# A change to a kernel

A Trainium2 kernel in raw Bass. Each change is traced through the code before it is run; then its result is given, and at the end why.

## The inputs

From the reference program:

~~~python
kernel_name = 'mk_xattn_ffn_d2_seqx_r8_80cbb8'
~~~

The reference program's inputs, by name, type and shape:

~~~text
x: float32 [32, 64, 256]
ctx_2048: float32 [32, 64, 256]
mask_BxS2_ik0: int32 [32, 64]
L0_xattn_Wq: float32 [256, 256]
L0_xattn_Wg: float32 [256, 256]
L0_xattn_bg: float32 [256]
L0_xattn_Wkv: float32 [512, 256]
L0_xattn_Wo: float32 [256, 256]
L0_ffn_gate_w: float32 [8, 256]
L0_ffn_w_gate: float32 [8, 128, 256]
L0_ffn_w_up: float32 [8, 128, 256]
L0_ffn_w_down: float32 [8, 256, 128]
L0_ffn_sh_gate: float32 [256, 256]
L0_ffn_sh_up: float32 [256, 256]
L0_ffn_sh_down: float32 [256, 256]
L0_ffn_se_gate_w: float32 [1, 256]
L1_xattn_Wq: float32 [256, 256]
L1_xattn_bq: float32 [256]
L1_xattn_Wk: float32 [256, 256]
L1_xattn_bk: float32 [256]
L1_xattn_Wv: float32 [256, 256]
L1_xattn_bv: float32 [256]
L1_xattn_Wo: float32 [256, 256]
L1_xattn_bo: float32 [256]
L1_xattn_ln_gamma: float32 [256]
L1_xattn_ln_beta: float32 [256]
L1_xattn_residual_scale: float32 []
L1_ffn_W0: float32 [1024, 256]
L1_ffn_bias0: float32 [1024]
L1_ffn_W1: float32 [256, 1024]
L1_ffn_bias1: float32 [256]
~~~

## The kernel

This version passes the check below. Parts that the changes do not touch are left out, as marked.

~~~python
from contextlib import ExitStack
import numpy as np
import concourse.bass as bass
from concourse import mybir
F32 = mybir.dt.float32
F32R = mybir.dt.float32r
F16 = mybir.dt.float16
I32 = mybir.dt.int32
U32 = mybir.dt.uint32
ALU = mybir.AluOpType
ACT = mybir.ActivationFunctionType
AXIS = mybir.AxisListType
# ... lines 13 to 15 left out
TILES = TOKENS // P
# ... lines 17 to 56 left out
FFN_USED = KC * W1_COLS + (EXPERTS + SH // P) * D
FFN_CHUNK = -(-FFN_USED // TILES // 2) * 2
FFN_COLS = FFN_CHUNK * TILES
# ... lines 60 to 64 left out
L1_CHUNK = L1_COLS // TILES
# ... lines 66 to 70 left out
X_T, X_Q, X_O, X_C, X_S = 0, 3, 4, 5, (6, 1)
X_K, X_V = (7, 2), (6, 1)
M_T, M_H, M_O = 5, (1, 2, 3, 6), 7
class Slot:
# ... lines 75 to 82 left out
    def is_at(self, at):
        return isinstance(self.at, int) and self.at == at
# ... lines 85 to 87 left out
def after(eng, sem, t, back=0, base=0, per=1, extra=0):
    if isinstance(t, int) and t - back < 0:
        if base:
            eng.wait_ge(sem, base)
        return
    eng.wait_ge(sem, t * per + (base + per * (1 - back) + extra))
def build(nc, A, out):
    xs_d = nc.dram_tensor("xs_rows", (XROWS, D), F32, kind="Internal").ap()
    ys_d = nc.dram_tensor("ys_rows", (BLOCKS * P, D), F32, kind="Internal").ap()
    with ExitStack() as ctx:
        def sb(name, shape, dt=F32):
            return ctx.enter_context(nc.sbuf_tensor(name, shape, dt))
        def sem(name):
            return ctx.enter_context(nc.semaphore(name))
        x = sb("x", [P, TILES, D])
        raw = sb("raw", [P, L0_COLS])
# ... lines 104 to 167 left out
                at += n
            assert at <= arena.shape[1], at
            return parts
        def ring(ap):
            return ap.rearrange("p (r n) -> p r n", r=2)
        xTh, xTl, aTh, aTl = map(ring, carve(ar, [512] * 4))
        cTh, cTl = carve(ar, [2048, 1536, 512, 512])[2:]
        cTh, cTl = ring(cTh), ring(cTl)
        (mX,) = map(ring, carve(ar, [1024]))
        (xn,) = map(ring, carve(af, [512]))
        _, ek, rk, eq, rq, kk, qq, thg, ag, vx, smat, az = carve(af, [512] * 9 + [2 * 2 * VC, 4 * 2 * VC, D])
        ek, rk, kk, thg, ag, vx = map(ring, (ek, rk, kk, thg, ag, vx))
        vx = [vx[:, r, :].rearrange("p (c n) -> p c n", c=2) for r in range(2)]
        smat = smat.rearrange("p (r b n) -> p r b n", r=2, b=2)
        xT2h, xT2l = (w[:, 0:KC * TOKENS].rearrange("p (c n) -> p c n", c=KC) for w in (w1h, w1l))
        xn2 = [rows_early[:, i, :] for i in range(6)] + [rows_late[:, i, :] for i in range(2)]
        route_sc = raw[:, 1476:1636].rearrange("p (t n) -> p t n", n=ROUTES)
        top_v = raw[:, 1636:1764].rearrange("p (t n) -> p t n", n=8)
        picks = raw[:, 1764:2020].rearrange("p (k t e) -> p k t e", k=2, e=EXPERTS)
        member = raw[:, 2020:2148].rearrange("p (t e) -> p t e", e=EXPERTS)
        place = raw[:, 2148:2276].rearrange("p (t e) -> p t e", e=EXPERTS)
        picked = raw[:, 2276:2532].rearrange("p (k t e) -> p k t e", k=2, e=EXPERTS)
        _, hid, _, cmp, zeros = carve(af, [512, 3 * 512, 3584, 896, D])
        hid = hid.rearrange("p (r n) -> p r n", r=3)
        cmp = cmp[:, 0:2 * BLOCKS * EXPERTS].rearrange("p (r b e) -> p r b e", r=2, e=EXPERTS)
        hTh, hTl = (w[:, 0:2048].rearrange("p (r m n) -> p r m n", r=2, m=2) for w in (w0h, w0l))
        _, gub, _, xb = carve(af, [512, 512, 1024, 2048])
        xb = xb.rearrange("p (r b n) -> p r b n", r=4, b=2)
        gub = gub.rearrange("p (r b n) -> p r b n", r=2, b=2)
        yb = ring(raw[:, 1024:2048])
        _, bxh, bxl, bhh, _, bhl = carve(ar, [1024, 1024, 1024, 512, 1024, 512])
        bxh, bxl, bhh, bhl = map(ring, (bxh, bxl, bhh, bhl))
        gy = [raw[:, r * 2 * D:(r + 1) * 2 * D].rearrange("p (k n) -> p k n", k=2) for r in range(2)]
        gy += [rows_early[:, 2 * r:2 * r + 2, :] for r in range(3)] + [rows_late[:, :, :]]
        _, pp, cn, _, dl = map(ring, carve(af, [1536, 2048, 512, 1344, 512]))
        dn = carve(af, [5952, 768])[1].rearrange("p (r n) -> p r n", r=3)
        assert 2 * FFN_CHUNK <= 964 and 2532 <= L0_COLS
        qb = raw[:, 1024:2048]
        qb = qb.rearrange("p (r c b j q) -> p r c b j q", r=2, c=KC, b=2, j=2)
        w0h_kept, w0l_kept, wfh0, wfh1, wfh2, wfl0, wfl1, wfl2 = kept
        NKB, NVB = 4 * 2 * P, 4 * PAIRS * PVC
        kb_at = [(wfh0, 0), (wfh0, NKB), (wfh2, 0), (wfh2, NKB), (wfh1, 0), (wfl0, 0), (wfl1, 0), (wfl2, 0)]
        vb_at = [(w0h_kept, 0), (w0h_kept, NVB), (w0l_kept, 0), (w0l_kept, NVB)] + [(w, NKB) for w, _ in kb_at[4:]]
        kb = [w[:, a:a + NKB].rearrange("p (r c b h k) -> p r c b h k", r=2, c=KC, b=2, h=2) for w, a in kb_at]
        vb_flat = [w[:, a:a + NVB] for w, a in vb_at]
        vb = [w.rearrange("p (r b g n) -> p r b g n", r=2, b=2, g=PAIRS) for w in vb_flat]
        ctx_pair = [ctx_raw[:, :, :], ring(af[:, 1024:1536])]
        cT_pair = [(cTh, cTl), (ring(ctx_odd[:, 0:512]), ring(ctx_odd[:, 512:1024])), (aTh, aTl)]
        pp = [pp[:, r, :].rearrange("p (b i n) -> p b i n", b=2, i=2) for r in range(2)]
        mx16 = raw[:, 2048:2304]
        md16, me16, mo = carve(af, [512, 2048, 256, 1024])[1:]
        mx16 = mx16.bitcast(F16).rearrange("p (r n) -> p r n", r=2)
        md16 = md16.bitcast(F16).rearrange("p (r n t) -> p r n t", r=2, n=NFF)
        me16 = me16.bitcast(F16).rearrange("p (k n) -> p k n", k=2)
        mo = mo.rearrange("p (r k n) -> p r k n", r=2, k=2)
        mX = [mX[:, r, :].rearrange("p (c t) -> p c t", c=KC) for r in range(2)]
        mD = [w[:, 0:NFF * 2 * P].rearrange("p (n t) -> p n t", n=NFF) for w in (w0h, w0l)]
        def wmat(h, l, at, k, n):
            return [w[:, at:at + k * n].rearrange("p (k n) -> p k n", k=k) for w in (h, l)]
        kvw, qw, gw, ow = (wmat(w0h, w0l, at, KC, n) for at, n in ((L0_KV, 512), (L0_Q, D), (L0_G, D), (L0_O, D)))
        downs = [w[2] for w in (wfh, wfl)]
        q1w, k1w, v1w, o1w = (wmat(w1h, w1l, at, KC, D) for at in (L1_Q, L1_K, L1_V, L1_O))
        m0w = wmat(w1h, w1l, L1_W0, KC, FF)
# ... lines 231 to 237 stand in the diff
        setup_v, setup_p = sem("setup_vector"), sem("setup_pool")
        w_hi, w_lo = sem("weights_hi"), sem("weights_lo")
        ln_stat, ln_moment, ln_var, ln_rstd = sem("ln_stats"), sem("ln_moments"), sem("ln_var"), sem("ln_rstd")
        a_moments, a_shifted = sem("a_moments"), sem("a_shifted")
        xn_ready, xT_psum, xT_hi, xT_lo = sem("xn_ready"), sem("xT_psum"), sem("xT_hi"), sem("xT_lo")
        ctx_hi, ctx_lo = sem("ctx_hi"), sem("ctx_lo")
        x_done = [sem(f"x_done{i}") for i in range(3)]
        router_in = sem("router_weights_in")
        x_block_in = [sem(f"x_block_in{i}") for i in range(4)]
        y_stored = [sem(f"y_stored{i}") for i in range(2)]
        y_row_in = [sem(f"y_row_in{i}") for i in range(RING)]
        rows_scattered, tails_zeroed = [sem(f"rows_scattered{i}") for i in range(8)], sem("tails_zeroed")
        block = ctx.enter_context(nc.Block())
        def product(out_ap, left, right, first=True, last=True):
            (lh, ll), (rh, rl) = left, right
            nc.tensor.matmul(out_ap, lh, rh, start=first, stop=False)
            nc.tensor.matmul(out_ap, lh, rl, start=False, stop=False)
            return nc.tensor.matmul(out_ap, ll, rh, start=False, stop=last)
        def ln_stats(dve, t):
            dve.wait_ge(x_done[2], t + 1)
            if t < 2:
                dve.wait_ge(S2["x_moments"], 3 * TILES)
            else:
                dve.wait_ge(ln_var, t - 1)
            nc.vector.bn_stats(st[:, t % 2, :], x[:, t, :]).then_inc(ln_stat, 1)
        def ln_aggr(dve, t):
            dve.wait_ge(ln_stat, t + 1)
            nc.vector.bn_aggr(mv[:, t % 2, :], st[:, t % 2, :]).then_inc(ln_moment, 1)
        def ln_rstd_step(pool, t):
            r = t % 2
            pool.wait_ge(ln_moment, t + 1)
            nc.gpsimd.tensor_tensor(ve[:, r:r + 1], mv[:, r, 1:2], eps[:, 0:1], ALU.add).then_inc(ln_var, 1)
            pool.wait_ge(ln_var, t + 1)
            if t >= 2:
                pool.wait_ge(xn_ready, LN_BASE[3] + t - 1)
            nc.gpsimd.tensor_tensor(rstd[:, r:r + 1], ve[:, r:r + 1], mhalf[:, 0:1], ALU.pow).then_inc(ln_rstd, 1)
        def ln_norm(dve, t):
            r = t % 2
            dve.wait_ge(ln_rstd, t + 1)
            if t >= 2:
                dve.wait_ge(xT_psum, LN_BASE[3] + t - 1)
            nc.vector.tensor_scalar(mx16[:, r, :], x[:, t, :], mv[:, r, 0:1], rstd[:, r:r + 1],
                                    ALU.subtract, ALU.mult).then_inc(xn_ready, 1)
        def transpose_x(pe, stage, t, r, bank):
            base = LN_BASE[stage]
            after(pe, xn_ready, t, 0, base)
            after(pe, xT_lo, t, 1, base)
            for c in range(KC):
                last = nc.tensor.transpose(PS[:, bank, c * P:(c + 1) * P], xn[:, r, c * P:(c + 1) * P], ident[:, :])
            last.then_inc(xT_psum, 1)
        def xT_hi_step(act, stage, t, r, bank):
            base = LN_BASE[stage]
            after(act, xT_psum, t, 0, base)
            after(act, xT_lo, t, 2, base)
            nc.scalar.activation(xTh[:, :, r * P:(r + 1) * P], PS[:, bank, 0:D].rearrange("p (c t) -> p c t", c=KC),
                                 ACT.Copy).then_inc(xT_hi, 1)
        def xT_lo_step(dve, stage, t, r, bank):
            after(dve, xT_hi, t, 0, LN_BASE[stage])
            at = slice(r * P, (r + 1) * P)
            nc.vector.tensor_tensor(xTl[:, :, at], PS[:, bank, 0:D].rearrange("p (c t) -> p c t", c=KC),
                                    xTh[:, :, at].bitcast(F32), ALU.subtract).then_inc(xT_lo, 1)
        def xT(r, c):
            return [w[:, c, r * P:(r + 1) * P] for w in (xTh, xTl)]
# ... lines 301 to 308 left out
        def in_ring(eng, sems, t, r, before=0):
            eng.wait_ge(sems[r], t * 8 + (16 - 8 * r + 16 * before))
        def ctx_hi_step(act, t, r):
            in_ring(act, ctx_in, t, r)
            after(act, S0["kv_psum"], t, 2)
            after(act, ctx_lo, t, 2)
            nc.scalar.activation(cTh[:, :, r * P:(r + 1) * P], ctx_raw[:, r, :].rearrange("p (c t) -> p c t", c=KC),
                                 ACT.Copy).then_inc(ctx_hi, 1)
        def ctx_lo_step(pool, t, r):
            after(pool, ctx_hi, t)
            after(pool, S0["kv_psum"], t, 2)
# ... lines 320 to 332 left out
        def by_chunk(p):
            return ctx_pair[p % 2].rearrange("p r (c t) -> p c r t", c=KC)
        def ffn_pieces(t):
            at = t * FFN_CHUNK
            for part, (a, b) in enumerate(FFN_PARTS):
                first, last = max(a, at), min(b, at + FFN_CHUNK)
                if first < last:
                    yield part, slice(first - a, last - a), slice(first - at, last - at)
        def weights_hi_step(act, turn, t, r):
            in_ring(act, w_in, t, r, 8 * turn)
            if turn == 0:
                for part, to, at in ffn_pieces(t):
                    last = nc.scalar.activation(wfh[part][:, to], raw[:, r * FFN_CHUNK + at.start:r * FFN_CHUNK + at.stop],
                                                ACT.Copy)
            else:
                last = nc.scalar.activation(w1h[:, bass.ts(t, L1_CHUNK)], raw[:, r * FFN_CHUNK:r * FFN_CHUNK + L1_CHUNK],
                                            ACT.Copy)
            last.then_inc(w_hi, 1)
        def weights_lo_step(pool, turn, t, r):
            after(pool, w_hi, t, 0, TILES * turn)
            if turn == 0:
                for part, to, at in ffn_pieces(t):
                    last = nc.gpsimd.tensor_tensor(
                        wfl[part][:, to], raw[:, r * FFN_CHUNK + at.start:r * FFN_CHUNK + at.stop],
                        wfh[part][:, to].bitcast(F32), ALU.subtract)
            else:
                to = bass.ts(t, L1_CHUNK)
                last = nc.gpsimd.tensor_tensor(w1l[:, to], raw[:, r * FFN_CHUNK:r * FFN_CHUNK + L1_CHUNK],
                                               w1h[:, to].bitcast(F32), ALU.subtract)
            last.then_inc(w_lo, 1)
        S0 = {n: sem("s0_" + n) for n in (
            "kv_psum", "q_psum", "g_psum", "k_parts", "v_ready", "q_parts", "gate_tanh", "k_ready", "q_ready",
            "ktv_psum", "s_ready", "attn_psum", "den", "z", "az", "ag_ready", "agT_psum", "agT_hi", "agT_lo",
            "o_psum")}
        R = {n: sem("route_" + n) for n in (
            "setup", "weights_hi", "weights", "moments", "shift", "xn", "T", "hi", "lo", "psum", "scores", "top",
            "gap", "gap_e", "mix", "member", "carry", "rank_psum", "total_psum", "place", "table", "rows", "words", "tails", "first")}
        S1 = {n: sem("s1_" + n) for n in (
            "g_psum", "u_psum", "gate", "a", "h", "h_hi", "h_lo", "o_psum")}
        E = {n: sem("e_" + n) for n in (
            "T", "x_hi", "x_lo", "gu", "silu", "h", "hT", "h_hi", "h_lo", "y", "y_out")}
        x_shared = sem("x_shared")
        S2 = {n: sem("s2_" + n) for n in (
            "ctx_lo", "zeroed", "zeroed_dve", "q_psum", "k_psum", "v_psum", "q_ready", "kb_ready", "vb_ready", "scores_psum", "clipped", "probs", "pv_psum",
            "sums", "cn_ready", "cnT_psum", "cnT_hi", "cnT_lo", "o_psum", "delta", "x_moments", "d_moments",
            "shifted", "normed", "scaled", "beta")}
        S3 = {n: sem("s3_" + n) for n in (
            "x_ready", "h_psum", "gelu", "d_ready", "o_psum", "e16", "o_ready")}
        stored = [sem("stored0"), sem("stored1")]
        @block.sync
        def _(sp):
            def load(dst, src, s):
                sp.dma_start(dst, src).then_inc(s, 16)
            x_d = A["x"].rearrange("(t p) d -> p t d", p=P)
            load(x[:, 0:2, :], x_d[:, 0:2, :], x_in[0])
            load(ident[:, :], A["ident"], x_in[0])
            load(ctx_raw[:, 0, :], A["ctxT"][0], ctx_in[0])
            for i in range(4):
                load(raw[:, W0_AT[i]:W0_AT[i + 1]], A["w_l0"][:, W0_AT[i]:W0_AT[i + 1]], w0_in[i])
            load(bg_raw[:, :], A["bg"], const_in)
            load(x[:, 2:4, :], x_d[:, 2:4, :], const_in)
            load(blockmask[:, :], A["blockmask"], const_in)
            load(ctx_raw[:, 1, :], A["ctxT"][1], ctx_in[1])
            load(raw[:, W0_AT[4]:], A["w_l0"][:, W0_AT[4]:], w0_in[4])
# ... lines 397 to 418 stand in the diff
                    load_w(0, i * 2 + r, r)
            for r in range(2):
                load_w(0, TILES - 2 + r, r)
            sp.wait_ge(R["setup"], 2)
            load(xs_d[EXPERTS * REGION:, :].rearrange("(b p) d -> p b d", p=P),
                 zeros.unsqueeze(1).to_broadcast([P, TAIL, D]), tails_zeroed)
            def load_ctx_pair(p):
                if p == 0:
                    sp.wait_ge(ctx_lo, TILES)
                elif p == 1:
                    sp.wait_ge(S1["h_lo"], 2 * GROUPS_SH)
                else:
                    sp.wait_ge(*lo_done(p - 2))
                load(ctx_pair[p % 2], A["ctxT"][2 * p:2 * p + 2].rearrange("t p d -> p t d"), ctx_in[p % 2])
            load_ctx_pair(0)
            sp.wait_ge(R["tails"], 2)
            for e in range(EXPERTS):
                row = sp.value_load(tail_i[0:1, e:e + 1], min_val=0, max_val=XROWS - P)
                load(xs_d[bass.ds(row, P), :], zeros, tails_zeroed)
            sp.wait_ge(R["rows"], 1)
            places = {}
            def load_places(j):
                _, values = nc.values_load_multi_w_load_instructions(
                    row_i[0:1, 2 * j:2 * j + 2 * LOAD], engines=[mybir.EngineType.SP], min_val=0, max_val=XROWS - P,
                    skip_runtime_bounds_check_because="a block's row is a multiple of 128 under the number of rows")
                for k in range(LOAD):
                    places[j + k] = values[2 * k:2 * k + 2]
            def load_block(j):
                if j % LOAD == 0:
                    load_places(j)
                if j >= 4:
                    sp.wait_ge(E["T"], j - 3)
                for b, row in enumerate(places.pop(j)):
                    load(xb[:, j % 4, b, :], xs_d[bass.ds(row, P), :], x_block_in[j % 4])
            def store_block(j):
                sp.wait_ge(E["y_out"], j + 1)
                load(ys_d[2 * j * P:(2 * j + 2) * P, :].rearrange("(b p) d -> p b d", p=P),
                     yb[:, j % 2, :].rearrange("p (b d) -> p b d", b=2), y_stored[j % 2])
            sp.wait_ge(tails_zeroed, 16 * (EXPERTS + 1))
            for done in rows_scattered:
                sp.wait_ge(done, 16 * 2 * TILES // 8)
            for j in range(4):
                load_block(j)
            for t in range(2):
                load_w(1, t, t)
            for j in range(BPAIRS):
                if j + 4 < BPAIRS:
                    load_block(j + 4)
                if j >= 2:
                    store_block(j - 2)
                if 2 <= j - WEIGHTS_AT + 1 < TILES:
                    load_w(1, j - WEIGHTS_AT + 1, (j + 1) % 2)
                if j in LOAD_CTX_AT:
                    load_ctx_pair(LOAD_CTX_AT.index(j) + 1)
            for j in range(BPAIRS - 2, BPAIRS):
                store_block(j)
            for p in range(4, CPAIRS):
                load_ctx_pair(p)
            out_d = out.rearrange("(g k p) d -> g p k d", p=P, k=2)
            with sp.Fori(0, GROUPS // 2) as i:
                for r in range(2):
                    sp.wait_ge(S3["o_ready"], i * 2 + (r + 1))
                    load(out_d[i * 2 + r], mo[:, r, :, :], stored[r])
            for r in range(2):
                sp.wait_ge(stored[r], 16 * GROUPS // 2)
        @block.gpsimd
        def _(pool):
# ... lines 486 to 514 left out
            def slot0(s):
                if s.is_at(0):
# ... lines 517 to 563 left out
                    nc.gpsimd.indirect_dma_start(
                        out=gy[t % RING][:, k, :], out_offset=None, in_=ys_d,
                        in_offset=bass.IndirectOffsetOnAxis(posy[:, k, t:t + 1], 0)).then_inc(y_row_in[t % RING], 16)
            def joint_rstd(n):
                kinds = slice(0 if n < TILES else 1, 2 if n >= JOIN else 1)
                wide = kinds.stop - kinds.start
                at, before = n % TILES, shift_count(n - 1)
                if n < TILES:
                    pool.wait_ge(S2["x_moments"], 3 * n + 3)
                if n >= JOIN:
                    pool.wait_ge(S2["d_moments"], 2 * (n - JOIN) + 2)
                nc.gpsimd.tensor_tensor(vej[:, at, kinds], mvj[:, at, kinds, 1], eps[:, 0:wide],
                                        ALU.add).then_inc(S2["shifted"], 1)
                pool.wait_ge(S2["shifted"], before + 1)
                nc.gpsimd.tensor_tensor(rj[:, at, kinds], vej[:, at, kinds], mhalf[:, 0:wide],
                                        ALU.pow).then_inc(S2["shifted"], 1)
                pool.wait_ge(S2["shifted"], before + 2)
                for k in range(kinds.start, kinds.stop):
                    nc.gpsimd.tensor_scalar(sj[:, at, k:k + 1], mvj[:, at, k, 0:1], rj[:, at, k:k + 1], -1.0,
                                            ALU.mult, ALU.mult).then_inc(S2["shifted"], 1)
            def add_beta(t):
                pool.wait_ge(xn_ready, LN_BASE[2] + t + 1)
                nc.gpsimd.tensor_tensor(x[:, t, :], x[:, t, :], rows[:, 3, :], ALU.add).then_inc(S2["beta"], 1)
            def add_delta(t):
                pool.wait_ge(S2["beta"], t + 1)
                pool.wait_ge(S2["scaled"], t + 1)
                nc.gpsimd.tensor_tensor(x[:, t, :], x[:, t, :], dn[:, t % 3, :], ALU.add).then_inc(x_done[2], 1)
            pool.wait_ge(E["gu"], 2 * BPAIRS)
            values_setup(6, 4)
            ctx_pair_lo(2)
            pool.wait_ge(E["y"], BPAIRS)
            values_setup(7, 5)
            pool.wait_ge(w_lo, 2 * TILES)
            pool.wait_ge(R["first"], 6)
            for r in range(2):
                pool.wait_ge(y_stored[r], 16 * BPAIRS // 2)
            for t in range(3):
                gather(t)
            joint_rstd(0)
            gather(3)
            joint_rstd(1)
            gather(4)
            joint_rstd(2)
            gather(5)
            def slot2(s):
                if s.at + 3 < TILES + JOIN:
                    joint_rstd(s.at + 3)
                if TILES - 3 <= s.at < TILES + 1:
                    ln_rstd_step(pool, s.at - TILES + 3)
                if tile := s.tile(6):
                    gather(tile[0])
                if tile := s.tile(-1):
                    add_beta(tile[0])
                if tile := s.tile(-7):
                    add_delta(tile[0])
            each_slot(0, TILES + 4, slot2)
            for t in range(4, 6):
                ln_rstd_step(pool, t)
            for t in range(TILES - 2, TILES):
                add_delta(t)
            for t in range(6, TILES):
                ln_rstd_step(pool, t)
        @block.scalar
# ... lines 627 to 633 stand in the diff
            xT_hi_step(act, 0, 0, 0, B_T)
            split_hi(1)
            xT_hi_step(act, 0, 1, 1, B_T)
            split_hi(2)
            split_hi(3)
            ctx_hi_step(act, 1, 1)
            split_hi(4)
            def route_norm(u):
                act.wait_ge(R["shift"], 3 * u + 3)
                if u >= 8:
                    act.wait_ge(R["T"], u - 7)
                    act.wait_ge(rows_scattered[u % 8], 32)
                nc.scalar.activation(xn2[u % 8], x[:, u, :], ACT.Identity, bias=r_shift[:, u:u + 1],
                                     scale=r_rstd[:, u:u + 1]).then_inc(R["xn"], 1)
            def route_hi(u):
                act.wait_ge(R["T"], u + 1)
                nc.scalar.activation(xT2h[:, :, u * P:(u + 1) * P],
                                     PS[:, B_T, D:2 * D].rearrange("p (c t) -> p c t", c=KC),
                                     ACT.Copy).then_inc(R["hi"], 1)
            def norm(t):
                act.wait_ge(a_shifted, 4 * (t // 2) + 4)
                act.wait_ge(xT_psum, t - 1)
                nc.scalar.activation(xn[:, t % 2, :], x[:, t, :], ACT.Identity, bias=a_shift[:, t:t + 1],
                                     scale=a_rstd[:, t:t + 1]).then_inc(xn_ready, 1)
            def attended_hi(t):
                act.wait_ge(S0["agT_psum"], t + 1)
                if t >= 2:
                    act.wait_ge(S0["o_psum"], t - 1)
                    act.wait_ge(S0["agT_lo"], t - 1)
                nc.scalar.activation(aTh[:, t % 2, :], PS[:, B_TA, 0:D], ACT.Copy).then_inc(S0["agT_hi"], 1)
            def slot0(s):
                if s.at >= 1 and (tile := s.tile(1)):
                    if s.at >= 5:
                        act.wait_ge(R["T"], s.at - 4)
                    after(act, S0["g_psum"], tile[0], 2)
                    xT_hi_step(act, 0, *tile, B_T)
                if tile := s.tile(-5):
                    route_hi(tile[0])
                if tile := s.tile(-2):
                    attended_hi(tile[0])
                if tile := s.tile(0):
                    t, r = tile
                    after(act, S0["kv_psum"], t)
                    after(act, S0["k_ready"], t, 2)
                    nc.scalar.activation(ek[:, r, :], PS[:, B_KV, 0:D], ACT.Exp)
                    nc.scalar.activation(rk[:, r, :], PS[:, B_KV, 0:D], ACT.Relu).then_inc(S0["k_parts"], 1)
                    after(act, S0["ktv_psum"], t, 2)
# ... lines 681 to 687 stand in the diff
                    norm(tile[0])
                    ctx_hi_step(act, *tile)
                if s.ring == 0 and s.tile(0):
                    after(act, S0["q_psum"], s.pair)
                    after(act, S0["q_ready"], s.pair, 1)
                    nc.scalar.activation(eq, PS[:, B_Q, :], ACT.Exp)
                    nc.scalar.activation(rq, PS[:, B_Q, :], ACT.Relu).then_inc(S0["q_parts"], 1)
                if s.is_at(0):
                    ctx_hi_step(act, 2, 0)
                    norm(2)
                if tile := s.tile(0):
                    t, r = tile
                    after(act, S0["g_psum"], t)
                    after(act, S0["ag_ready"], t, 2)
                    nc.scalar.activation(thg[:, r, :], PS[:, B_GO, 0:D], ACT.Tanh,
                                         scale=0.5).then_inc(S0["gate_tanh"], 1)
                if tile := s.tile(-3):
                    route_norm(tile[0])
                if tile := s.tile(0):
                    weights_hi_step(act, 0, *tile)
            each_slot(0, TILES - 1, slot0)
            def shared_tanh(q):
                act.wait_ge(S1["g_psum"], q + 1)
                if q < 3:
                    act.wait_ge(S0["k_ready"], TILES)
                    act.wait_ge(S0["q_ready"], TILES // 2)
                else:
                    act.wait_ge(S1["h_lo"], q - 2)
                if q < SILU_FROM:
                    nc.scalar.activation(hid[:, q % 3, :], PS[:, H_G[q % 2], :], ACT.Tanh, scale=0.5).then_inc(S1["gate"], 1)
                else:
                    nc.scalar.activation(hid[:, q % 3, :], PS[:, H_G[q % 2], :], ACT.Silu).then_inc(S1["gate"], 1)
            def shared_hi(q):
                g, m = divmod(q, 2)
                act.wait_ge(S1["h"], q + 1)
                if g >= 2:
                    act.wait_ge(S1["o_psum"], 4 * (g - 1))
                nc.scalar.activation(hTh[:, g % 2, m, :], hid[:, q % 3, :], ACT.Copy).then_inc(S1["h_hi"], 1)
            attended_hi(TILES - 2)
            route_hi(TILES - 5)
            route_norm(TILES - 3)
            shared_tanh(0)
            route_hi(TILES - 4)
            attended_hi(TILES - 1)
            route_norm(TILES - 2)
            shared_hi(0)
            shared_tanh(1)
            route_hi(TILES - 3)
            route_norm(TILES - 1)
            shared_hi(1)
            shared_tanh(2)
            route_hi(TILES - 2)
            route_hi(TILES - 1)
            shared_hi(2)
            shared_tanh(3)
            act.wait_ge(R["gap"], 2)
            nc.scalar.activation(gap_e[:, :, :], gaps[:, :, :], ACT.Exp).then_inc(R["gap_e"], 1)
            shared_hi(3)
            for q in range(4, 2 * GROUPS_SH):
                shared_tanh(q)
                shared_hi(q)
            def block_x_hi(j):
                act.wait_ge(E["T"], j + 1)
                if j >= 2:
# ... lines 752 to 857 left out
            def halves_up(g):
# ... lines 859 to 861 left out
                for k in range(2):
                    src = PS[:, M_T if g else X_Q, k * P:(k + 1) * P].bitcast(F16).rearrange("p (c t) -> p c t", c=KC)
                    nc.scalar.activation(mX[g % 2][:, :, k * P:(k + 1) * P], src, ACT.Copy).then_inc(S3["x_ready"], 1)
# ... lines 865 to 886 left out
            def slot2(s):
# ... lines 888 to 897 left out
                if s.is_at(TILES - 1):
# ... lines 899 to 901 left out
                if s.is_at(TILES):
# ... lines 903 to 905 left out
                if s.is_at(TILES + 1):
# ... lines 907 to 914 left out
        def _(dve):
# ... lines 916 to 918 left out
            def split_w0(i):
                a, b = W0_AT[i:i + 2]
                dve.wait_ge(w0_hi, i + 1)
                nc.vector.tensor_tensor(w0l[:, a:b], raw[:, a:b], w0h[:, a:b].bitcast(F32),
                                        ALU.subtract).then_inc(w0_lo, 1)
# ... lines 924 to 956 left out
            dve.wait_ge(x_in[0], 32)
# ... lines 958 to 969 left out
            dve.wait_ge(const_in, 16 * 3)
# ... lines 971 to 1029 left out
                nc.vector.tensor_copy(posi[:, :, tiles], posf[:, :, tiles]).then_inc(done, 1)
            def attended(t):
                r = t % 2
                at = PS[:, B_A, 0:2 * VC].rearrange("p (c n) -> p c n", c=2)
                den, hz = (tiny[:, r, a:a + HEADS].rearrange("p (c h) -> p c h", c=2) for a in (0, HEADS))
                dve.wait_ge(S0["attn_psum"], t + 1)
                nc.vector.tensor_scalar(den, at[:, :, P:VC], 1e-6, 2.0, ALU.add, ALU.mult).then_inc(S0["den"], 1)
                dve.wait_ge(S0["den"], t + 1)
                nc.vector.reciprocal(hz, den).then_inc(S0["z"], 1)
                dve.wait_ge(S0["z"], t + 1)
                nc.vector.tensor_tensor(
                    az.rearrange("p (c h e) -> p c h e", c=2, h=HPC),
                    at[:, :, 0:P].rearrange("p c (h e) -> p c h e", h=HPC),
                    hz.unsqueeze(3).to_broadcast([P, 2, HPC, HD]), ALU.mult).then_inc(S0["az"], 1)
                dve.wait_ge(S0["az"], t + 1)
                dve.wait_ge(S0["gate_tanh"], t + 1)
                if t >= 2:
                    dve.wait_ge(S0["agT_psum"], t - 1)
                nc.vector.scalar_tensor_tensor(out=ag[:, r, :], in0=thg[:, r, :], scalar=1.0, in1=az,
                                               op0=ALU.add, op1=ALU.mult).then_inc(S0["ag_ready"], 1)
            def add_attended(t):
                dve.wait_ge(S0["o_psum"], t + 1)
                nc.vector.tensor_tensor(x[:, t, :], PS[:, B_GO, D:2 * D], x[:, t, :], ALU.add).then_inc(x_done[0], 1)
            def attended_lo(t):
                dve.wait_ge(S0["agT_hi"], t + 1)
                if t >= 2:
                    dve.wait_ge(S0["o_psum"], t - 1)
                nc.vector.tensor_tensor(aTl[:, t % 2, :], PS[:, B_TA, 0:D], aTh[:, t % 2, :].bitcast(F32),
                                        ALU.subtract).then_inc(S0["agT_lo"], 1)
            def slot0(s):
                if s.at >= 1 and (tile := s.tile(1)):
                    if s.at >= 5:
                        dve.wait_ge(R["hi"], s.at - 4)
                    xT_lo_step(dve, 0, *tile, B_T)
                if tile := s.tile(-5):
                    route_lo(tile[0])
                if tile := s.tile(-2):
                    attended_lo(tile[0])
                if tile := s.tile(0):
                    t, r = tile
                    after(dve, S0["k_parts"], t)
                    after(dve, S0["ktv_psum"], t, 2)
                    nc.vector.scalar_tensor_tensor(out=kk[:, r, :], in0=ek[:, r, :], scalar=1.0, in1=rk[:, r, :],
                                                   op0=ALU.min, op1=ALU.add).then_inc(S0["k_ready"], 1)
                if tile := s.tile(-1):
                    attended(tile[0])
                if s.ring == 0 and s.tile(0):
                    after(dve, S0["q_parts"], s.pair)
                    after(dve, S0["attn_psum"], s.at, 1)
                    nc.vector.scalar_tensor_tensor(out=qq, in0=eq, scalar=1.0, in1=rq,
                                                   op0=ALU.min, op1=ALU.add).then_inc(S0["q_ready"], 1)
                if tile := s.tile(0):
                    t, r = tile
                    after(dve, S0["ktv_psum"], t)
                    after(dve, S0["attn_psum"], t, 2)
                    for b in range(2):
                        last = nc.vector.tensor_tensor(smat[:, r, b, :], PS[:, B_S + b, 0:2 * VC], blockmask[:, :],
                                                       ALU.mult)
                    last.then_inc(S0["s_ready"], 1)
                if tile := s.tile(-5):
                    route_scores(tile[0])
                if s.at % PER_BATCH == 1 and s.tile(-2 * PER_BATCH - 1):
                    places(s.at // PER_BATCH - 2)
                if tile := s.tile(-2):
# ... lines 1094 to 1099 stand in the diff
                if tile := s.tile(-5):
# ... lines 1101 to 1107 stand in the diff
                dve.wait_ge(S1["gate"], q + 1)
                nc.vector.scalar_tensor_tensor(out=hid[:, q % 3, :], in0=hid[:, q % 3, :], scalar=1.0,
                                               in1=PS[:, H_G[q % 2], :], op0=ALU.add, op1=ALU.mult).then_inc(S1["a"], 1)
            def hidden(q):
                dve.wait_ge(S1["u_psum"], q + 1)
                if q < SILU_FROM:
                    dve.wait_ge(S1["a"], q + 1)
                    nc.vector.tensor_tensor(hid[:, q % 3, :], hid[:, q % 3, :], PS[:, H_U[q % 2], :],
                                            ALU.mult).then_inc(S1["h"], 1)
                else:
                    dve.wait_ge(S1["gate"], q + 1)
                    nc.vector.scalar_tensor_tensor(out=hid[:, q % 3, :], in0=hid[:, q % 3, :], scalar=2.0,
                                                   in1=PS[:, H_U[q % 2], :], op0=ALU.mult,
                                                   op1=ALU.mult).then_inc(S1["h"], 1)
            def hidden_lo(q):
                g, m = divmod(q, 2)
                dve.wait_ge(S1["h_hi"], q + 1)
                nc.vector.tensor_tensor(hTl[:, g % 2, m, :], hid[:, q % 3, :], hTh[:, g % 2, m, :].bitcast(F32),
                                        ALU.subtract).then_inc(S1["h_lo"], 1)
            def add_shared(t):
                dve.wait_ge(S1["o_psum"], t + 1)
                if t == TILES - 1:
                    dve.wait_ge(R["xn"], TILES)
                dve.wait_ge(R["mix"], 2)
                nc.vector.scalar_tensor_tensor(out=x[:, t, :], in0=PS[:, H_O[t % 4], 0:D], scalar=mix[:, 1, t:t + 1],
                                               in1=x[:, t, :], op0=ALU.mult, op1=ALU.add).then_inc(x_shared, 1)
            totals = PS[:, B_TA, TOTAL_AT:TOTAL_AT + EXPERTS]
            def gap_step():
                nc.vector.tensor_tensor(gaps[:, 0, :], top_v[:, :, 1], top_v[:, :, 0], ALU.subtract).then_inc(R["gap"], 1)
                nc.vector.tensor_scalar(gaps[:, 1, :], route_sc[:, :, EXPERTS], -1.0, None, ALU.mult).then_inc(R["gap"], 1)
            def mixing():
                dve.wait_ge(R["gap_e"], 1)
                nc.vector.tensor_scalar(mix_d[:, :, :], gap_e[:, :, :], 2.0, 2.0, ALU.mult, ALU.add).then_inc(R["mix"], 1)
                dve.wait_ge(R["mix"], 1)
                nc.vector.reciprocal(mix[:, :, :], mix_d[:, :, :]).then_inc(R["mix"], 1)
                dve.wait_ge(R["mix"], 2)
                nc.vector.tensor_tensor(mix2[:, :], mix[:, 0, :], gap_e[:, 0, :], ALU.mult).then_inc(R["mix"], 1)
            def tails():
                dve.wait_ge(R["total_psum"], 1)
                nc.vector.scalar_tensor_tensor(out=tail_f[:, :], in0=iota8[:, :], scalar=float(REGION), in1=totals,
                                               op0=ALU.mult, op1=ALU.add).then_inc(R["tails"], 1)
                nc.vector.tensor_scalar(e_blocks[:, :], totals, 1.0 / P, None, ALU.mult).then_inc(R["table"], 1)
                dve.wait_ge(R["tails"], 1)
                nc.vector.tensor_copy(tail_i[:, :], tail_f[:, :]).then_inc(R["tails"], 1)
            def block_table():
                over = cmp[:, 0, 0:TILES, :].rearrange("p t e -> p (t e)").rearrange("p (e t) -> p e t", e=EXPERTS)
                upto, past, skipped = cmp[:, 1, 0:EXPERTS, :], cmp[:, 0, :, :], cmp[:, 1, :, :]
                done = R["table"]
                dve.wait_ge(done, 1)
                nc.vector.tensor_tensor(over, wide(e_blocks, 2, TILES), wide(step[:, 0:TILES], 1, EXPERTS),
                                        ALU.is_gt).then_inc(done, 1)
                dve.wait_ge(done, 2)
                nc.vector.tensor_reduce(e_blk[:, :], over, AXIS.X, ALU.add).then_inc(done, 1)
                dve.wait_ge(done, 3)
                nc.vector.tensor_tensor(upto, upto8[:, :, :], wide(e_blk, 1, EXPERTS), ALU.mult).then_inc(done, 1)
                dve.wait_ge(done, 4)
                nc.vector.tensor_reduce(e_end[:, :], upto, AXIS.X, ALU.add).then_inc(done, 1)
                dve.wait_ge(done, 5)
                nc.vector.tensor_tensor(e_first[:, :], e_end[:, :], e_blk[:, :], ALU.subtract).then_inc(R["first"], 1)
                nc.vector.tensor_tensor(past, wide(step[:, 0:BLOCKS], 2, EXPERTS), wide(e_end, 1, BLOCKS),
                                        ALU.is_ge).then_inc(done, 1)
                dve.wait_ge(done, 6)
                nc.vector.tensor_reduce(b_exp[:, :], past, AXIS.X, ALU.add).then_inc(done, 1)
# ... lines 1171 to 1447 left out
            def slot2(s):
# ... lines 1449 to 1465 left out
                if s.is_at(TILES):
# ... lines 1467 to 1479 left out
                if s.is_at(TILES):
# ... lines 1481 to 1500 left out
        def _(pe):
# ... lines 1502 to 1506 left out
            pe.wait_ge(x_in[0], 32)
# ... lines 1508 to 1577 left out
            def slot0(s):
                if tile := s.tile(0):
                    t, r = tile
                    after(pe, ctx_lo, t)
                    after(pe, ctx_hi, t)
                    if s.is_at(0):
                        keep_busy(WARM[1])
                    after(pe, S0["v_ready"], t, 1)
                    for c in range(KC):
                        if s.is_at(0):
                            pe.wait_ge(w0_lo, c + 1)
# ... lines 1589 to 1592 left out
                if s.ring == 0 and s.tile(0):
                    after(pe, xT_lo, s.at, -1)
                    after(pe, S0["q_parts"], s.pair, 1)
                    if s.is_at(0):
                        pe.wait_ge(w0_lo, 3)
# ... lines 1598 to 1603 left out
                if tile := s.tile(0):
                    t, r = tile
                    after(pe, xT_lo, t)
                    after(pe, S0["gate_tanh"], t, 1)
                    after(pe, x_done[0], t, 3)
                    if s.is_at(0):
                        pe.wait_ge(w0_lo, 4)
# ... lines 1611 to 1617 left out
                if tile := s.tile(0):
                    t, r = tile
                    after(pe, S0["k_ready"], t)
                    after(pe, S0["v_ready"], t)
                    after(pe, S0["s_ready"], t, 1)
# ... lines 1623 to 1671 left out
            pe.wait_ge(w_lo, TILES)
# ... lines 1673 to 1753 left out
            def keys(p):
                pe.wait_ge(*lo_done(p))
                if p == 0:
                    pe.wait_ge(w_lo, TILES + 4)
# ... lines 1758 to 1815 left out
            pe.wait_ge(w_lo, 2 * TILES)
# ... lines 1817 to 1918 left out
            def slot2(s):
                if tile := s.tile(0):
                    scores(tile[0])
                if s.is_at(0):
# ... lines 1923 to 1925 left out
                if s.is_at(TILES):
# ... lines 1927 to 1934 left out
                if s.is_at(TILES + 2):
# ... lines 1936 to 1938 left out
                if s.is_at(TILES - 2):
                    pe.wait_ge(setup_v, 8)
                    halves_T(0)
                if s.is_at(TILES + 1):
# ... lines 1943 to 1953 left out
def laid_out(i):
# ... lines 1955 to 1965 left out
    a["w_ffn"] = ffn.reshape(P, TILES, FFN_CHUNK).transpose(1, 0, 2)
    l1 = np.concatenate([by_contraction(i[n]) for n in ("L1_xattn_Wq", "L1_xattn_Wk", "L1_xattn_Wv", "L1_xattn_Wo",
                                                        "L1_ffn_W0", "L1_ffn_W1")], 1)
    a["w_l1"] = l1.reshape(P, TILES, L1_CHUNK).transpose(1, 0, 2)
# ... lines 1970 to 1995 left out
~~~

## The check

Each version is built for the chip and then run in the instruction-level simulator with its race detector on. The run must end, and the outputs must be finite and agree with the reference within bounds. A version can fail by a data race, a semaphore race, a deadlock, NaN or inf, wrong values, a read of memory that it has not written, or a refusal by the build. The simulator fills memory that was never written with NaN and refuses most reads of bytes that still belong to an earlier tile. The race detector takes semaphore waits and drains, with what follows from them, as order. Queue order serves between TensorE's matmuls and transposes, except in the row-tile case below; on another engine it does not order a compute instruction's write after an earlier compute instruction's read, whatever the distance. It also counts as data races, when nothing orders them, two engines on one PSUM bank and 32-partition quadrant, reads included; two matmuls from different row tiles of one tiling mode into one bank and quadrant; and two Pool instructions in which different Q7 cores both read or both write the same 16 partitions, the cores being counted from each operand's start partition. A wait on an engine's compute instruction covers its earlier compute instructions. Most reads of SBUF or PSUM bytes last written under another tensor's name are refused, padding included.

## Change 1, to the kernel above

~~~diff
--- before.py
+++ after.py
@@ -231,7 +231,7 @@
         m1w = wmat(w1h, w1l, L1_W1, NFF, D)
         x_in = [sem("x_ident_in"), sem("x_in_rest")]
         const_in, late_in = sem("const_x_in"), sem("late_in")
-        w0_in = [sem(f"w0_in{i}") for i in range(5)]
+        w0_in = [sem(f"w0_in{i}") for i in range(4)] + [sem("w0_out_x_in")]
         w0_hi, w0_lo = sem("w0_hi"), sem("w0_lo")
         ctx_in = [sem("ctx_in0"), sem("ctx_in1")]
         w_in = [sem("w_in0"), sem("w_in1")]
@@ -397,22 +397,23 @@
             def load_ctx(t, r):
                 after(sp, ctx_lo, t, 2)
                 load(ctx_raw[:, r, :], A["ctxT"][t], ctx_in[r])
+            def load_w(turn, t, r):
+                src, n = ((A["w_ffn"], FFN_CHUNK), (A["w_l1"], L1_CHUNK))[turn]
+                after(sp, w_lo, t, 2, TILES * turn)
+                load(raw[:, r * FFN_CHUNK:r * FFN_CHUNK + n], src[t], w_in[r])
             load_ctx(2, 0)
-            load(x[:, 4:TILES, :], x_d[:, 4:TILES, :], x_in[1])
+            load(x[:, 4:6, :], x_d[:, 4:6, :], w0_in[4])
             load_ctx(3, 1)
+            sp.wait_ge(w0_lo, 5)
+            load_w(0, 0, 0)
+            load(x[:, 6:TILES, :], x_d[:, 6:TILES, :], x_in[1])
+            load_w(0, 1, 1)
             for c in range(KC):
                 t, at = divmod(c * W1_COLS + ROUTER_AT, FFN_CHUNK)
                 load(rw_raw[:, c, :], A["w_ffn"][t][:, at:at + ROUTES], router_in)
             for dst, name in ((headmask, "headmask"), (iota8, "iota8"), (cols, "cols"), (rs, "rs"), (mask_i, "mask")):
                 load(dst[:, :], A[name], late_in)
             load(rows[:, :, :], A["rows"], late_in)
-            def load_w(turn, t, r):
-                src, n = ((A["w_ffn"], FFN_CHUNK), (A["w_l1"], L1_CHUNK))[turn]
-                after(sp, w_lo, t, 2, TILES * turn)
-                load(raw[:, r * FFN_CHUNK:r * FFN_CHUNK + n], src[t], w_in[r])
-            sp.wait_ge(w0_lo, 5)
-            for t in range(2):
-                load_w(0, t, t)
             with sp.Fori(1, TILES // 2 - 1) as i:
                 for r in range(2):
                     load_ctx(i * 2 + (2 + r), r)
@@ -627,7 +628,7 @@
         def _(act):
             def split_hi(i):
                 a, b = W0_AT[i:i + 2]
-                act.wait_ge(w0_in[i], 16)
+                act.wait_ge(w0_in[i], 32 if i == 4 else 16)
                 nc.scalar.activation(w0h[:, a:b], raw[:, a:b], ACT.Copy).then_inc(w0_hi, 1)
             ctx_hi_step(act, 0, 0)
             split_hi(0)
@@ -681,7 +682,7 @@
                     act.wait_ge(setup_p, 4)
                     nc.scalar.activation(vx[r][:, :, 0:P], PS[:, B_KV, D:2 * D].rearrange("p (c n) -> p c n", c=2),
                                          ACT.Copy).then_inc(S0["v_ready"], 1)
-                if s.is_at(1):
+                if s.is_at(3):
                     act.wait_ge(router_in, 16 * KC)
                     nc.scalar.activation(rwh, rw_raw[:, :, :], ACT.Copy).then_inc(R["weights_hi"], 1)
                 if (tile := s.tile(2)) and s.at:
@@ -1094,6 +1095,8 @@
                     add_attended(tile[0])
                     route_stats(tile[0])
                 if s.is_at(0):
+                    dve.wait_ge(w0_in[4], 32)
+                if s.is_at(2):
                     dve.wait_ge(x_in[1], 16)
                 if tile := s.tile(4):
                     moments(tile[0])
@@ -1101,7 +1104,7 @@
                     route_top(tile[0])
                 if s.at % PER_BATCH == 0 and s.tile(-2 * PER_BATCH):
                     choose(s.at // PER_BATCH - 2)
-                if s.is_at(2):
+                if s.is_at(3):
                     setup_late()
             each_slot(0, TILES - 1, slot0)
             def gate_factor(q):
~~~

### Trace

1. The diff, in order.
 - `w0_in[4]` becomes its own entry, named `w0_out_x_in`; the list still has five semaphores.
 - SP: `load_w` is defined earlier. The `x[:, 4:TILES, :]` load splits into `x[:, 4:6, :]` on `w0_in[4]` and `x[:, 6:TILES, :]` on `x_in[1]`. The `w0_lo` wait for 5 and `load_w(0, 0, 0)` move ahead of the second x load, and `load_w(0, 1, 1)` comes right after it. The router, `late_in` and `rows` loads now follow all of these.
 - ACT: `split_hi(4)` waits for 32. The `rwh` conversion moves from slot 1 to slot 3.
 - DVE: slot 0 waits `w0_in[4]` at 32, slot 2 waits `x_in[1]` at 16, and `setup_late()` moves from slot 2 to slot 3.

2. Counting on `w0_in[4]`. Increments: 16 from `load(raw[:, W0_AT[4]:], ...)` and 16 from the x[4:6] load, 32 in total. Could a wait be met by a mixture of the two? The Trainium skill's DMA page warns that two DMAs in flight on one semaphore can fill an intermediate count. Both visible waits ask for 32, the whole total, so both DMAs have fully landed. No wait at 16 is left, since `split_hi` uses `32 if i == 4 else 16`. This closes.

3. Can `split_hi(4)` at 32 deadlock? SP reaches the x[4:6] load after `load_ctx(2, 0)`, which waits `ctx_lo` for 2*1 + (0 + 1*(1-2)) = 1. That needs ctx_lo for tile 0, which needs `ctx_hi_step(act, 0, 0)`, the first ACT instruction. The x[4:6] load itself waits for nothing. `load_ctx(3, 1)`, which waits `ctx_lo` at 2, is issued after it, and `ctx_hi_step(act, 1, 1)` precedes `split_hi(4)` on ACT anyway. There is no cycle.

4. The `w0_lo` wait for 5 on SP. The fifth increment is DVE's `split_w0(4)`, behind `w0_hi` 5, behind ACT's `split_hi(4)`. DVE's slot0 is printed apart from helper bodies and calls no `split_w0`, so the call stands in the prologue, left out of the print. Does that call wait for anything SP now sends later? What SP delays is x[6:], `router_in`, `late_in` and `rows`. The `x_in[1]` wait sits in slot 2, after the prologue; `router_in` is waited for by ACT in slot 3. The `late_in` waits are in left-out lines. `setup_late()` is a slot 3 call by its placement, and nothing printed puts a `late_in` wait ahead of `split_w0(4)`. No cycle appears in the printed lines.

5. `raw` reuse. `load_w(0, 0, 0)` writes `raw[:, 0:FFN_CHUNK]` and `load_w(0, 1, 1)` the next chunk; twice the chunk is at most 964 columns. For t = 0 and 1, `after(sp, w_lo, t, 2, 0)` has t - 2 below 0 and base 0, so it waits for nothing. The earlier readers of these bytes are `split_hi(i)` on ACT and `split_w0(i)` on DVE. `w0_lo` at 5 covers DVE's five reads, and each of those waited on `w0_hi`, which covers ACT's. Both load_w calls remain after that wait. The order per ring is also kept: `w_in[0]` reaches 16 from t = 0 and `w_in[1]` reaches 16 from t = 1, as `in_ring` expects (0*8+16 = 16; 1*8+8 = 16).

6. Who reads x[4] and x[5], and is the new load ordered before them? At slot 0 `s.tile(4)` calls `moments(4)`, after `dve.wait_ge(w0_in[4], 32)`; at slot 1 it calls `moments(5)`, covered by the same wait. The body of `moments` is left out; its argument is the tile, and even a pair-wise read at 4 would take 4 and 5, both landed. ACT's `norm(4)` comes at slot 2 behind `a_shifted` at 4*2+4 = 12. That increment follows from the moments, so DVE's wait carries over.

7. Who reads x[6] onward? `moments(6)` is at slot 2, after `dve.wait_ge(x_in[1], 16)`, which stands immediately before the `s.tile(4)` call. Tiles 7 to 15 follow, the last at slot 11. In slots 0 to 2 `add_attended` and `route_stats` touch tile at-2, so tile 0 at most; `norm` touches at+2, so tile 4 at slot 2. None touches x[6:] early. `x_in[1]` receives one increment of 16, matching the wait.

8. Can DVE's slot 2 wait hang? SP issues x[6:] after `w0_lo` 5, reached before the slot loop, and with no other wait in between. It completes independently of slots 0 and 1.

9. The router weights. ACT waits `router_in` for 16*KC, the full count, in slot 3. SP's loads of `rw_raw` come before its `Fori(1, ...)` and wait for nothing more. Is anyone expecting `R["weights_hi"]` before ACT's slot 3 in a way that closes a loop? The consumer lines are left out. `setup_late()` moves to slot 3 in the same diff. If it is the consumer, ACT's step in slot 3 comes before `route_norm(0)` and needs only `k_parts`, `v_ready` and earlier DVE work (`k_ready` of tile 1). DVE's call sits at the end of its slot 3. ACT gets there without that call, so the pair cannot wait on each other.

10. Is `setup_late` still ahead of its users? In the slot loop, the printed routing work that could need it is `route_scores` from slot 5 on (`s.tile(-5)`), and `choose` and `places` from later still. On ACT, `route_norm(0)` in slot 3 needs `R["shift"]` at 3, from statistics that `route_stats(0)` started in slot 2. If that shift also needed setup values, DVE would reach the end of slot 3 without waiting on anything ACT issues after `route_norm(0)`: its slot 3 waits are `k_parts`, `ktv_psum`, `attn_psum`, `o_psum` and the like for tiles up to 3, fed earlier in ACT's slot. No cycle forms.

11. Operands and space: no new tensor or bank, only DMAs over slices of x and a semaphore in place of another. The count of semaphores is unchanged.

12. Weighing. The riskiest new access is `moments(6)` reading x[6:], whose load now waits behind `w0_lo` 5; it is closed by `dve.wait_ge(x_in[1], 16)` at slot 2. The shared semaphore is closed by waits at its full total of 32. The remaining doubt lies in the left-out consumers of `weights_hi` and `late_in`. The forecast is a pass.

Verdict before the run: it passes the check (chance of passing: 87 in 100).

### Result

The version passed the check. It also gave the right result on a Trainium2 chip.

## Why change 1 passed

A near version failed with a semaphore race:

~~~text
SemaphoreRace: DVE (I-2990) waits for semaphore $102 const_x_in >= 48, which can be met by SP (I-70) (incremented it to 16), SP (I-71) (incremented it to 32), SP (I-72) (incremented it to 48) and also by SP (I-71) (incremented it to 32), SP (I-72) (incremented it to 48), SP (I-77) (incremented it to 64): on hardware the wait may pass after either.
~~~

From that version to this one:

~~~diff
--- before.py
+++ after.py
@@ -232,5 +232,5 @@
         x_in = [sem("x_ident_in"), sem("x_in_rest")]
         const_in, late_in = sem("const_x_in"), sem("late_in")
-        w0_in = [sem(f"w0_in{i}") for i in range(5)]
+        w0_in = [sem(f"w0_in{i}") for i in range(4)] + [sem("w0_out_x_in")]
         w0_hi, w0_lo = sem("w0_hi"), sem("w0_lo")
         ctx_in = [sem("ctx_in0"), sem("ctx_in1")]
@@ -403,5 +403,5 @@
                 load(raw[:, r * FFN_CHUNK:r * FFN_CHUNK + n], src[t], w_in[r])
             load_ctx(2, 0)
-            load(x[:, 4:6, :], x_d[:, 4:6, :], const_in)
+            load(x[:, 4:6, :], x_d[:, 4:6, :], w0_in[4])
             load_ctx(3, 1)
             sp.wait_ge(w0_lo, 5)
@@ -629,5 +629,5 @@
             def split_hi(i):
                 a, b = W0_AT[i:i + 2]
-                act.wait_ge(w0_in[i], 16)
+                act.wait_ge(w0_in[i], 32 if i == 4 else 16)
                 nc.scalar.activation(w0h[:, a:b], raw[:, a:b], ACT.Copy).then_inc(w0_hi, 1)
             ctx_hi_step(act, 0, 0)
@@ -1096,5 +1096,5 @@
                     route_stats(tile[0])
                 if s.is_at(0):
-                    dve.wait_ge(const_in, 16 * 4)
+                    dve.wait_ge(w0_in[4], 32)
                 if s.is_at(2):
                     dve.wait_ge(x_in[1], 16)
~~~

The easiest place to break was the semaphore of the early `x[:, 4:6, :]` load. The near version put it on `const_in`. That semaphore already carried three loads (`bg_raw`, `x[:, 2:4, :]`, `blockmask`), and DVE waits for them with `dve.wait_ge(const_in, 16 * 3)`. A fourth increment made 48 reachable in more than one way. The message names two: SP I-70, I-71 and I-72, or I-71, I-72 and I-77. The wait could then pass with one of the first three loads still unfinished.

This version puts the load on `w0_in[4]`, beside the last `raw` load, so `const_in` has exactly three increments again. Both printed waits on `w0_in[4]` ask for its whole total: ACT's `act.wait_ge(w0_in[i], 32 if i == 4 else 16)` and DVE's `dve.wait_ge(w0_in[4], 32)`. Only one set of increments gives 32.

The deciding rule is that a wait must not be satisfiable by different sets of DMA increments. It comes from the message. The Trainium skill's DMA page agrees: with two DMAs in flight on one semaphore, completions of the later one can fill the count of the earlier. Keeping ACT's wait at 16 beside the shared load was not run; likely the same race.

The trace in hindsight. Step 2 decided it: two loads on `w0_in[4]`, 32 in total, and both printed waits at 32. It did not say that this choice also keeps `const_in` at 48.

Step 9 is false in saying ACT's slot 3 "needs only `k_parts`, `v_ready` and earlier DVE work". ACT itself raises those two, and before `s.is_at(3)` it also waits on PE and Pool through `g_psum`, `xT_psum`, `agT_psum`, `kv_psum`, `ktv_psum` and `setup_p`. None of these is shown to depend on the moved step.

Step 10 is false in saying that DVE's slot 3 waits are for tiles up to 3 and are fed earlier in ACT's slot. `xT_lo_step` there waits on `xT_hi` for tile 4, which ACT raises at the start of its slot 3, and `ktv_psum`, `attn_psum` and `o_psum` come from PE. Nothing printed makes these wait for `route_norm(0)`, so its conclusion stands.

Steps 4, 6, 9 and 10 rested on left-out lines: the `split_w0(4)` call, the body of `moments`, and the bodies of `setup_late` and `route_scores`. The pass settles those doubts for the checker, and the chip run gave the right result.

To carry over. When a load is added to or moved onto a semaphore that other loads use, list every wait on it: a wait below the new total, with nothing ordering the added load after it or after the increments it counts, can be met by the wrong DMAs.
